# A change to a kernel

A Trainium2 kernel in Tile for eight cores. Each change is traced through the code before it is run; then its result is given, and at the end why.

## The kernel

This version passes the check below. Lines that stand in the diff are not repeated here, as marked.

~~~python
import numpy as np
import concourse.bass as bass
import concourse.tile as tile
from concourse import mybir
from concourse.kernels.custom_comms.mesh import tile_mesh_allgather_device
F = mybir.dt.float32
B = mybir.dt.bfloat16
H = mybir.dt.float16
I32 = mybir.dt.int32
ACT = mybir.ActivationFunctionType
OP = mybir.AluOpType
# ... lines 12 to 19 stand in the diff
    ident = np.eye(128)
    ustrict = (i[:, None] < i[None, :]).astype(np.float64)
    rm = np.zeros((128, 128))
    for e in range(128):
        j = e % 8
        if j < 4:
            rm[e + 4, e] = -1.0
        else:
# ... lines 28 to 50 stand in the diff
    for p in prevs:
# ... lines 52 to 305 stand in the diff
        op = pp.tile([128, 16, 9], F, name="op", tag="b")
        for h in range(16):
            for i in range(2):
                nc.tensor.matmul(op[:, h, :], lhsT=Ps[i][:, h, :], rhs=va[:, qb + i, h, :], start=(i == 0), stop=(i == 1))
        rd = dp.tile([128, 16], F, name="rd", bufs=2)
# ... lines 311 to 317 stand in the diff
        nc.vector.tensor_copy(oT[:], oTp[:])
        ao = pp.tile([128, 128], F, name="ao", tag="b")
        nc.tensor.matmul(ao[:], lhsT=oT[:], rhs=k.woT[:], start=True, stop=True)
        nc.vector.tensor_tensor(b1[:, qb, :], ao[:], zr[:, qb, :], OP.add)
        st2 = dp.tile([128, 6], F, name="st2", bufs=2)
# ... lines 323 to 341 stand in the diff
            nc.tensor.matmul(fp[:, c, :], lhsT=k.w1T[:, c, :], rhs=h2T[:, qb, :], start=True, stop=False)
# ... lines 343 to 353 stand in the diff
    out = outs[0]
# ... lines 355 to 362 stand in the diff
        k.wp, k.dp = wp, dp
        class PP:
# ... lines 365 to 400 stand in the diff
        def load_experts(lo, hi):
# ... lines 402 to 440 stand in the diff
        nc.vector.tensor_tensor(k.Wr_c[:], Wr[:], wm[:], OP.subtract)
        k.Wr_hi = wp.tile([128, 8], B, name="Wr_hi")
# ... lines 443 to 487 stand in the diff
        tile_mesh_allgather_device(tc, every[:], xo[:].rearrange("p b d -> p (b d)"), "R p f -> S p R f", replica_groups=[list(range(8))])
        nc.sync.dma_start(out=out[0].rearrange("(r p b) d -> p r (b d)", p=128, b=2), in_=every[:])
~~~

## The check

Each version is built for the chip and then run in the instruction-level simulator with its race detector on. The run must end, and the outputs must be finite and agree with the reference within bounds. A version can fail by a data race, a semaphore race, a deadlock, NaN or inf, wrong values, a read of memory that it has not written, or a refusal by the build. The simulator fills memory that was never written with NaN and refuses most reads of bytes that still belong to an earlier tile. Tile gives a tile its slot at its first write; tiles of one tag take their slots in the order in which the code first writes them, while other ready work may be reordered; a deadlock over slots is found when the kernel is built.

## Change 1, to the kernel above

~~~diff
--- before.py
+++ after.py
@@ -12,8 +12,11 @@
 AX = mybir.AxisListType
 EPS = 1e-5
 WINDOW = 125
+CAP = 64
+NS = 7 * CAP
+RT8 = float(np.sqrt(8.0))
 def input_shard_spec():
-    return {}
+    return {"L0_attn_x": (None, ("core_a", "core_b", "hbm"), None)}
 def _consts():
     import ml_dtypes
     i = np.arange(128)
@@ -28,23 +31,24 @@
             rm[e - 4, e] = 1.0
     own = ((i[None, :] - i[:, None] >= 0) & (i[None, :] - i[:, None] < WINDOW)).astype(np.float64)
     prev = ((i[None, :] + 128 - i[:, None]) < WINDOW).astype(np.float64)
+    hd = i // 8
+    before = (hd // 4) * 4 + (hd % 4 + 3) % 4
+    bdrot = (hd[:, None] == before[None, :]).astype(np.float64)
+    c1 = np.concatenate([ident, ustrict], 1).astype(ml_dtypes.bfloat16)
+    c2 = np.concatenate([rm, own, prev, bdrot], 1).astype(ml_dtypes.bfloat16)
     qm = ((i[:, None] % 32) // 8 == np.arange(4)[None, :]).astype(np.float64)
-    bd = (i[:, None] // 8 == i[None, :] // 8).astype(np.float64)
-    cb = np.concatenate([ident, ustrict, rm, own, prev, bd], 1).astype(ml_dtypes.bfloat16)
-    s8 = (i[:, None] % 32 == 8 * np.arange(4)[None, :]).astype(np.float64)
-    wt = np.tile((8 - np.arange(8))[None, :], (128, 1))
-    cf = np.concatenate([i[:, None], qm, wt, s8], 1).astype(np.float32)
+    even = (qm[:, 0] + qm[:, 2])[:, None]
+    cf = np.concatenate([i[:, None], qm, even, 1.0 - even], 1).astype(np.float32)
     inv = 1.0 / 10000.0 ** (np.arange(0, 8, 2) / 8.0)
-    tab = np.zeros((8, 128, 896), np.float64)
+    tab = np.zeros((8, 128, 642), np.float64)
     for c in range(8):
-        t = np.arange(384) + c * 256 - 128
+        t = np.arange(256) + c * 256
         f = t[None, :] * inv[i % 4][:, None]
-        tab[c, :, 0:384] = np.cos(f)
-        tab[c, :, 384:768] = np.sin(f)
-        tab[c, :, 768:896] = prev * (1.0 if c > 0 else 0.0)
-    return cb, cf, tab.astype(np.float16)
-def bcast(ap, shape):
-    return ap.broadcast_to(shape)
+        tab[c, :, 0:256] = np.cos(f)
+        tab[c, :, 256:512] = np.sin(f)
+        tab[c, :, 512:640] = prev * (1.0 if c > 0 else 0.0)
+        tab[c, :, 640:642] = 1.0 if c > 0 else 0.0
+    return c1, c2, cf, tab.astype(np.float16)
 class K:
     pass
 def after(tc, inst, *prevs):
@@ -52,254 +56,246 @@
         if p is not None:
             tc.add_manual_dep(inst.ins, p.ins.name, mybir.DependencyInfo(mybir.DependencyClass.NoSync, mybir.DependencyReason.DATA), reason="issue order")
     return inst
-def moe(k, src, nb, cap, last):
+def moe(k, src, last, mid=None):
     nc, tc, wp, pp, dp = k.nc, k.tc, k.wp, k.pp, k.dp
-    T = nb * 128
-    ns = 7 * cap
     sfx = "_m2" if last else "_m1"
-    per = 128 // cap
-    rows = per * cap
-    ng = (7 + per - 1) // per
-    st = dp.tile([128, nb, 6], F, name="st" + sfx)
-    mv = dp.tile([128, nb, 2], F, name="mv" + sfx)
-    for b in range(nb):
-        nc.vector.bn_stats(st[:, b, :], src[:, b, :])
-    for b in range(nb):
-        nc.vector.bn_aggr(mv[:, b, :], st[:, b, :])
-    lnv = dp.tile([128, nb], F, name="lnv" + sfx)
-    r = dp.tile([128, nb], F, name="r" + sfx)
-    i0 = nc.scalar.activation(lnv[:], mv[:, :, 1], ACT.Ln, bias=k.eps[:, 0:1])
-    after(tc, i0, k.tbl)
-    i1 = nc.scalar.activation(r[:], lnv[:], ACT.Exp, scale=-0.5)
-    k.tbl = after(tc, nc.scalar.preload_act_table(ACT.Silu), i1)
-    L = pp.tile([128, nb, 8], F, name="L", tag="b")
+    st = dp.tile([128, 2, 6], F, name="st" + sfx)
+    mv = dp.tile([128, 2, 2], F, name="mv" + sfx)
+    r = dp.tile([128, 2], F, name="r" + sfx)
     if last:
-        tp = pp.tile([128, T], F, name="tpf", tag="b")
-        xT = dp.tile([128, T], F, name="xTf")
-        for b in range(nb):
-            nc.tensor.transpose(tp[:, b * 128:(b + 1) * 128], src[:, b, :], k.ident_f[:])
-        nc.vector.tensor_copy(xT[:], tp[:])
-        for b in range(nb):
-            nc.tensor.matmul(L[:, b, :], lhsT=xT[:, b * 128:(b + 1) * 128], rhs=k.Wr_c[:], start=True, stop=True)
+        L = k.L
     else:
-        tp = pp.tile([128, T], B, name="tpb", tag="b")
-        xT = dp.tile([128, T], B, name="xTb")
-        for b in range(nb):
+        tp = pp.tile([128, 256], B, name="tpb", tag="b")
+        xT = dp.tile([128, 256], B, name="xTb")
+        for b in range(2):
             nc.tensor.transpose(tp[:, b * 128:(b + 1) * 128], src[:, b, :], k.ident)
         nc.vector.tensor_copy(xT[:], tp[:])
-        for b in range(nb):
+        L = pp.tile([128, 2, 8], F, name="L", tag="b")
+        for b in range(2):
             nc.tensor.matmul(L[:, b, :], lhsT=xT[:, b * 128:(b + 1) * 128], rhs=k.Wr_hi[:], start=True, stop=False)
             nc.tensor.matmul(L[:, b, :], lhsT=xT[:, b * 128:(b + 1) * 128], rhs=k.Wr_lo[:], start=False, stop=True)
-    m = dp.tile([128, nb], F, name="m" + sfx)
-    mb = m[:].unsqueeze(2).broadcast_to([128, nb, 8])
+    m = dp.tile([128, 2], F, name="m" + sfx)
+    mb = m[:].unsqueeze(2).broadcast_to([128, 2, 8])
     nc.vector.reduce_max(m[:], L[:], axis=AX.X)
-    eq = dp.tile([128, nb, 8], F, name="eq" + sfx)
-    nc.vector.tensor_tensor(eq[:], L[:], mb, OP.is_ge)
-    wt = k.wt.unsqueeze(1).broadcast_to([128, nb, 8])
-    nc.vector.tensor_tensor(eq[:], eq[:], wt, OP.mult)
-    m2 = dp.tile([128, nb], F, name="m2" + sfx)
-    nc.vector.reduce_max(m2[:], eq[:], axis=AX.X)
-    oh = dp.tile([128, nb, 8], B, name="oh" + sfx)
-    nc.vector.tensor_tensor(oh[:], wt, m2[:].unsqueeze(2).broadcast_to([128, nb, 8]), OP.is_equal)
-    R = pp.tile([128, nb, 8], F, name="R", tag="b")
-    nc.tensor.matmul(R[:], lhsT=k.ones[0:1, :], rhs=k.base[cap][0:1, 0:nb, :], start=True, stop=False)
-    nc.tensor.matmul(R[:], lhsT=k.ustrict, rhs=oh[:], start=False, stop=(nb == 1))
-    for d in range(1, nb):
-        nc.tensor.matmul(R[:, d:, :], lhsT=k.ones[:], rhs=oh[:, 0:nb - d, :], start=False, stop=(d == nb - 1))
-    sl = dp.tile([128, nb, 8], F, name="sl" + sfx)
+    oh = dp.tile([128, 2, 8], B, name="oh" + sfx)
+    nc.vector.tensor_tensor(oh[:], L[:], mb, OP.is_ge)
+    R = pp.tile([128, 2, 8], F, name="R", tag="b")
+    nc.tensor.matmul(R[:], lhsT=k.ones[0:1, :], rhs=k.base[0:1, 0:2, :], start=True, stop=False)
+    nc.tensor.matmul(R[:], lhsT=k.ustrict, rhs=oh[:], start=False, stop=False)
+    nc.tensor.matmul(R[:, 1, :], lhsT=k.ones[:], rhs=oh[:, 0, :], start=False, stop=True)
+    for b in range(2):
+        nc.vector.bn_stats(st[:, b, :], src[:, b, :])
+    for b in range(2):
+        nc.vector.bn_aggr(mv[:, b, :], st[:, b, :])
+    nc.gpsimd.tensor_scalar(r[:], mv[:, :, 1], EPS, -0.5, OP.add, OP.pow)
+    sl = dp.tile([128, 2, 8], F, name="sl" + sfx)
+    slot = dp.tile([128, 2], F, name="slot" + sfx)
     nc.vector.tensor_tensor(sl[:], oh[:], R[:], OP.mult)
-    slot = dp.tile([128, nb], F, name="slot" + sfx)
     nc.vector.tensor_reduce(slot[:], sl[:], axis=AX.X, op=OP.add)
-    z = dp.tile([128, nb, 128], B, name="z" + sfx)
-    for b in range(nb):
+    z = dp.tile([128, 2, 128], B, name="z" + sfx)
+    for b in range(2):
         nc.vector.tensor_scalar(z[:, b, :], src[:, b, :], mv[:, b, 0:1], r[:, b:b + 1], OP.subtract, OP.mult)
-    zp = pp.tile([128, T], B, name="zp", tag="b")
-    for b in range(nb):
+    P = dp.tile([128, 2, NS], B, name="P" + sfx)
+    for b in range(2):
+        nc.vector.tensor_scalar(P[:, b, :], k.iota_h[:], slot[:, b:b + 1], None, OP.is_equal)
+    zp = pp.tile([128, 256], B, name="zp", tag="b")
+    for b in range(2):
         nc.tensor.transpose(zp[:, b * 128:(b + 1) * 128], z[:, b, :], k.ident)
-    zT = dp.tile([128, T], B, name="zT" + sfx)
+    zT = dp.tile([128, 256], B, name="zT" + sfx)
     after(tc, nc.scalar.copy(zT[:], zp[:]), k.tbl)
-    P = dp.tile([128, nb, ns], B, name="P" + sfx)
-    for b in range(nb):
-        nc.vector.tensor_scalar(P[:, b, :], k.iota_h[:, 0:ns], slot[:, b:b + 1], None, OP.is_equal)
-    xg = pp.tile([128, 2, 512], F, name="xg", tag="a")
-    xs = dp.tile([128, ns], B, name="xs" + sfx)
-    n0 = min(7, 512 // cap)
-    parts = [(0, 0, n0 * cap)] + ([(1, n0 * cap, ns)] if n0 < 7 else [])
-    for pi, lo, hi in parts:
-        for b in range(nb):
-            nc.tensor.matmul(xg[:, pi, 0:hi - lo], lhsT=z[:, b, :], rhs=P[:, b, lo:hi], start=(b == 0), stop=(b == nb - 1))
-    for pi, lo, hi in parts:
-        after(tc, nc.scalar.copy(xs[:, lo:hi], xg[:, pi, 0:hi - lo]), k.tbl)
-    acc = pp.tile([128, nb, 128], F, name="acc", tag="b")
-    opened = [False]
-    def add(out_, lhsT, rhs, stop=False):
-        nc.tensor.matmul(out_, lhsT=lhsT, rhs=rhs, start=not opened[0], stop=stop, skip_group_check=True)
-        opened[0] = True
-    hs = dp.tile([128, 4, T], B, name="hs" + sfx)
-    for c in range(4):
+    xg = pp.tile([128, NS], F, name="xg", tag="b")
+    xs = dp.tile([128, NS], B, name="xs" + sfx)
+    for b in range(2):
+        nc.tensor.matmul(xg[:], lhsT=z[:, b, :], rhs=P[:, b, :], start=(b == 0), stop=(b == 1))
+    after(tc, nc.scalar.copy(xs[:, 0:2 * CAP], xg[:, 0:2 * CAP]), k.tbl)
+    nc.vector.tensor_copy(xs[:, 2 * CAP:], xg[:, 2 * CAP:])
+    hs = dp.tile([128, 4, 256], B, name="hs" + sfx)
+    for cc in range(2):
         a = pp.tile([128, 2, 512], F, name="a", tag="a")
-        nc.tensor.matmul(a[:, 1, 0:T], lhsT=k.Wg_s[:, c::4], rhs=zT[:], start=True, stop=True)
-        nc.tensor.matmul(a[:, 0, 0:T], lhsT=k.Wu_s[:, c::4], rhs=zT[:], start=True, stop=True)
-        s = dp.tile([128, T], B, name="s_sh" + sfx, tag="s" + sfx, bufs=3)
-        after(tc, nc.scalar.activation(s[:], a[:, 1, 0:T], ACT.Silu), k.tbl)
-        nc.vector.scalar_tensor_tensor(hs[:, c, :], s[:], 0.5, a[:, 0, 0:T], OP.mult, OP.mult)
-    tok = (lambda b: slice(b, None, 2)) if last else (lambda b: slice(b * 128, (b + 1) * 128))
-    for b in range(nb):
-        for c in range(4):
-            add(acc[:, b, :], hs[:, c, tok(b)], k.Wd_s[:, c, :])
-    if last:
-        hl = dp.tile([128, 2, 2, 128], B, name="hl")
-        nc.gpsimd.tensor_copy(hl[:, 0], src[:])
-        nc.gpsimd.tensor_tensor(hl[:, 1], src[:], hl[:, 0], OP.subtract)
-        for b in range(2):
-            for i in range(2):
-                for q in range(2):
-                    add(acc[64 * q:64 * q + 64, b, :], k.ident[:, b::2], hl[:, i, q, :])
-    else:
-        add(acc[:], k.ident, src[:])
-    ta = dp.tile([128, nb, 8], F, name="ta" + sfx)
-    tb = dp.tile([128, nb, 8], F, name="tb" + sfx)
+        for half, W in ((1, k.Wg_s), (0, k.Wu_s)):
+            for c in range(2):
+                nc.tensor.matmul(a[:, half, c * 256:(c + 1) * 256], lhsT=W[:, 2 * cc + c::4], rhs=zT[:], start=True, stop=True)
+        s = dp.tile([128, 512], B, name="s" + sfx, tag="s", bufs=3)
+        after(tc, nc.scalar.activation(s[:], a[:, 1, :], ACT.Silu), k.tbl)
+        nc.vector.scalar_tensor_tensor(hs[:, 2 * cc:2 * cc + 2, :].rearrange("p c t -> p (c t)"), s[:], 0.5, a[:, 0, :], OP.mult, OP.mult)
+    ta = dp.tile([128, 2, 8], F, name="ta" + sfx)
+    tb = dp.tile([128, 2, 8], F, name="tb" + sfx)
     nc.vector.tensor_tensor(ta[:], mb, L[:], OP.subtract)
-    nc.gpsimd.tensor_tensor(ta[:], ta[:], r[:].unsqueeze(2).broadcast_to([128, nb, 8]), OP.mult)
+    nc.gpsimd.tensor_tensor(ta[:], ta[:], r[:].unsqueeze(2).broadcast_to([128, 2, 8]), OP.mult)
     after(tc, nc.scalar.activation(tb[:], ta[:], ACT.Tanh, scale=0.5), k.tbl)
     nc.gpsimd.tensor_scalar(ta[:], tb[:], 1.0, None, OP.add)
     nc.vector.reciprocal(ta[:], ta[:])
     nc.gpsimd.tensor_scalar(tb[:], tb[:], -1.0, 1.0, OP.mult, OP.add)
     nc.gpsimd.tensor_tensor(ta[:], ta[:], tb[:], OP.mult)
-    p = dp.tile([128, nb], F, name="p" + sfx)
+    p = dp.tile([128, 2], F, name="p" + sfx)
     nc.vector.tensor_reduce(p[:], ta[:], axis=AX.X, op=OP.add)
-    ph = dp.tile([128, nb], H, name="ph" + sfx)
+    ph = dp.tile([128, 2], H, name="ph" + sfx)
     with nc.allow_low_precision(reason="weight of a bf16 operand"):
         nc.vector.reciprocal(ph[:], p[:])
-    pq = pp.tile([128, 8], F, name="pq", tag="b")
-    for g in range(ng):
-        for b in range(nb):
-            w = min(rows, ns - g * rows)
-            nc.tensor.matmul(pq[0:w, g:g + 1], lhsT=P[:, b, g * rows:g * rows + w], rhs=ph[:, b:b + 1], start=(b == 0), stop=(b == nb - 1))
-    ps = dp.tile([rows, ng], F, name="psl" + sfx)
-    for lo, hi, w in ([(0, ng, rows)] if 7 % per == 0 else [(0, ng - 1, rows), (ng - 1, ng, cap)]):
-        nc.vector.tensor_copy(ps[0:w, lo:hi], pq[0:w, lo:hi])
-    slot_h = dp.tile([128, nb], H, name="sloth" + sfx)
+    slot_h = dp.tile([128, 2], H, name="sloth" + sfx)
     nc.vector.tensor_copy(slot_h[:], slot[:])
-    srow = pp.tile([128, T], F, name="srow", tag="b")
-    for b in range(nb):
+    srow = pp.tile([128, 256], F, name="srow", tag="b")
+    for b in range(2):
         nc.tensor.matmul(srow[:, b * 128:(b + 1) * 128], lhsT=slot_h[:, b:b + 1].broadcast_to([128, 128]), rhs=k.ident, start=True, stop=True)
-    srow_h = dp.tile([128, T], H, name="srowh" + sfx)
+    srow_h = dp.tile([128, 256], H, name="srowh" + sfx)
     nc.vector.tensor_copy(srow_h[:], srow[:])
-    PT = dp.tile([rows, ng, T], B, name="PT" + sfx)
-    for g in range(ng):
-        nc.vector.tensor_scalar(PT[:, g, :], srow_h[0:rows, :], float(g * rows), k.iota_p[0:rows, 0:1], OP.subtract, OP.is_equal)
-    y = dp.tile([rows, ng, 128], B, name="y" + sfx)
-    for g in range(ng):
-        es = list(range(g * per, min(7, g * per + per)))
-        if g % 4 == 0:
-            yp = pp.tile([rows, 4, 128], F, name="yp", tag="b")
-        for e in es:
-            a = pp.tile([128, 2, 512], F, name="a", tag="a")
-            for half, W in ((1, k.Wg), (0, k.Wu)):
+    PT = dp.tile([128, 4, 256], B, name="PT" + sfx)
+    tok = (lambda b: slice(b, None, 2)) if last else (lambda b: slice(b * 128, (b + 1) * 128))
+    acc = [None]
+    opened = [False]
+    def add(out_, lhsT, rhs, stop=False):
+        nc.tensor.matmul(out_, lhsT=lhsT, rhs=rhs, start=not opened[0], stop=stop, skip_group_check=True)
+        opened[0] = True
+    y = dp.tile([128, 4, 128], B, name="y" + sfx)
+    yp = pp.tile([128, 4, 128], F, name="yp", tag="b")
+    for g in range(4):
+        ne = 2 if g < 3 else 1
+        w = ne * CAP
+        a = pp.tile([128, 2, 512], F, name="a", tag="a")
+        for half, W in ((1, k.Wg), (0, k.Wu)):
+            for i in range(ne):
+                e = 2 * g + i
                 for c in range(4):
-                    nc.tensor.matmul(a[:, half, c * cap:(c + 1) * cap], lhsT=W[:, e, c::4], rhs=xs[:, e * cap:(e + 1) * cap], start=True, stop=True)
-            s = dp.tile([128, 4 * cap], B, name="s_e" + sfx, tag="s" + sfx, bufs=3)
-            after(tc, nc.scalar.activation(s[:], a[:, 1, 0:4 * cap], ACT.Silu), k.tbl)
-            h = dp.tile([128, 4 * cap], B, name="h_e" + sfx, tag="h" + sfx, bufs=3)
-            nc.vector.tensor_tensor(h[:], s[:], a[:, 0, 0:4 * cap], OP.mult)
-            o = (e - es[0]) * cap
+                    o = (i * 4 + c) * CAP
+                    nc.tensor.matmul(a[:, half, o:o + CAP], lhsT=W[:, e, c::4], rhs=xs[:, e * CAP:(e + 1) * CAP], start=True, stop=True)
+        s = dp.tile([128, 512], B, name="s" + sfx, tag="s", bufs=3)
+        after(tc, nc.scalar.activation(s[:, 0:4 * w], a[:, 1, 0:4 * w], ACT.Silu), k.tbl)
+        h = dp.tile([128, 512], B, name="h" + sfx, tag="h", bufs=3)
+        nc.vector.tensor_tensor(h[:, 0:4 * w], s[:, 0:4 * w], a[:, 0, 0:4 * w], OP.mult)
+        if g == 0:
+            pq = pp.tile([128, 4], F, name="pq", tag="b")
+            for gg in range(4):
+                for b in range(2):
+                    ww = min(128, NS - 128 * gg)
+                    nc.tensor.matmul(pq[0:ww, gg:gg + 1], lhsT=P[:, b, gg * 128:gg * 128 + ww], rhs=ph[:, b:b + 1], start=(b == 0), stop=(b == 1))
+            ps = dp.tile([128, 4], F, name="psl" + sfx)
+            nc.vector.tensor_copy(ps[:, 0:3], pq[:, 0:3])
+            nc.vector.tensor_copy(ps[0:64, 3:4], pq[0:64, 3:4])
+            acc = pp.tile([128, 2, 128], F, name="acc", tag="b")
+            for b in range(2):
+                for c in range(4):
+                    add(acc[:, b, :], hs[:, c, tok(b)], k.Wd_s[:, c, :])
+            if last:
+                for b in range(2):
+                    for q in range(2):
+                        add(acc[64 * q:64 * q + 64, b, :], k.ident_f[:, b::2], src[:, q, :])
+            else:
+                add(acc[:], k.ident, src[:])
+        nc.vector.tensor_scalar(PT[0:w, g, :], srow_h[0:w, :], float(g * 128), k.iota_p[0:w, 0:1], OP.subtract, OP.is_equal)
+        for i in range(ne):
             for c in range(4):
-                nc.tensor.matmul(yp[o:o + cap, g % 4, :], lhsT=h[:, c * cap:(c + 1) * cap], rhs=k.Wd[:, e, c, :], start=(c == 0), stop=(c == 3))
-        w = len(es) * cap
-        li = nc.scalar.activation(y[0:w, g, :], yp[0:w, g % 4, :], ACT.Copy, scale=ps[0:w, g:g + 1])
+                o = (i * 4 + c) * CAP
+                nc.tensor.matmul(yp[i * CAP:(i + 1) * CAP, g, :], lhsT=h[:, o:o + CAP], rhs=k.Wd[:, 2 * g + i, c, :], start=(c == 0), stop=(c == 3))
+        li = nc.scalar.activation(y[0:w, g, :], yp[0:w, g, :], ACT.Copy, scale=ps[0:w, g:g + 1])
         after(tc, li, k.tbl)
-        for b in range(nb):
-            add(acc[:, b, :], PT[0:w, g, tok(b)], y[0:w, g, :], stop=(g == ng - 1))
+        for b in range(2):
+            add(acc[:, b, :], PT[0:w, g, tok(b)], y[0:w, g, :], stop=(g == 3))
+        if mid and g in mid:
+            mid[g]()
     k.act_last = li
     return acc
 def attention(k, x1):
     nc, tc, wp, pp, dp = k.nc, k.tc, k.wp, k.pp, k.dp
-    st = dp.tile([128, 3, 6], F, name="sta")
-    mv = dp.tile([128, 3, 2], F, name="mva")
-    for b in range(3):
+    st = dp.tile([128, 2, 6], F, name="sta")
+    mv = dp.tile([128, 2, 2], F, name="mva")
+    for b in range(2):
         nc.vector.bn_stats(st[:, b, :], x1[:, b, :])
-    for b in range(3):
         nc.vector.bn_aggr(mv[:, b, :], st[:, b, :])
-    ln1 = dp.tile([128, 3], F, name="ln1")
-    ln2 = dp.tile([128, 3], F, name="ln2")
-    r1 = dp.tile([128, 3], F, name="r1")
-    r12 = dp.tile([128, 3], F, name="r12")
-    after(tc, nc.scalar.activation(ln2[:], mv[:, :, 1], ACT.Ln, bias=k.eps[:, 1:2], scale=1.0 + EPS), k.tbl)
-    nc.scalar.activation(r12[:], ln2[:], ACT.Exp, scale=-0.5)
-    after(tc, nc.scalar.activation(ln1[:], mv[:, :, 1], ACT.Ln, bias=k.eps[:, 0:1]), k.tbl)
-    nc.scalar.activation(r1[:], ln1[:], ACT.Exp, scale=-0.5)
-    zh = dp.tile([128, 3, 128], B, name="zh")
-    for b in range(3):
+    r1 = dp.tile([128, 2], F, name="r1")
+    r12 = dp.tile([128, 2], F, name="r12")
+    nc.gpsimd.tensor_scalar(r12[:], mv[:, :, 1], EPS * EPS / (1.0 + EPS), -0.5, OP.add, OP.pow)
+    nc.gpsimd.tensor_scalar(r1[:], mv[:, :, 1], EPS, -0.5, OP.add, OP.pow)
+    zh = dp.tile([128, 2, 128], B, name="zh")
+    zhp = pp.tile([128, 256], B, name="zhp", tag="b")
+    hT = dp.tile([128, 256], B, name="hT")
+    for b in range(2):
         nc.vector.tensor_scalar(zh[:, b, :], x1[:, b, :], mv[:, b, 0:1], r12[:, b:b + 1], OP.subtract, OP.mult)
-    zhp = pp.tile([128, 384], B, name="zhp", tag="b")
-    for b in range(3):
         nc.tensor.transpose(zhp[:, b * 128:(b + 1) * 128], zh[:, b, :], k.ident)
-    hT = dp.tile([128, 384], B, name="hT")
     nc.vector.tensor_scalar(hT[:], zhp[:], k.vec[:, 0:1], k.vec[:, 1:2], OP.mult, OP.add)
-    kp = pp.tile([128, 2, 512], F, name="kp", tag="a")
+    kp = pp.tile([128, 2, 256], F, name="kp", tag="b")
     for i in range(2):
-        nc.tensor.matmul(kp[:, i, 0:384], lhsT=k.wkT[:, i * 128:i * 128 + 128], rhs=hT[:], start=True, stop=True)
-    qp = pp.tile([128, 2, 512], F, name="qp", tag="a")
+        nc.tensor.matmul(kp[:, i, :], lhsT=k.wkT[:, i * 128:i * 128 + 128], rhs=hT[:], start=True, stop=True)
+    qp = pp.tile([128, 2, 256], F, name="qp", tag="b")
     for i in range(2):
-        nc.tensor.matmul(qp[:, i, 0:256], lhsT=k.wqT[:, i * 128:i * 128 + 128], rhs=hT[:, 128:384], start=True, stop=True)
-    vp = pp.tile([128, 3, 128], F, name="vp", tag="b")
-    for b in range(3):
+        nc.tensor.matmul(qp[:, i, :], lhsT=k.wqT[:, i * 128:i * 128 + 128], rhs=hT[:], start=True, stop=True)
+    vp = pp.tile([128, 2, 128], F, name="vp", tag="b")
+    for b in range(2):
         nc.tensor.matmul(vp[:, b, :], lhsT=hT[:, b * 128:(b + 1) * 128], rhs=k.wvT[:], start=True, stop=True)
-    ksq = dp.tile([128, 384], B, name="ksq")
+    hx = k.hx
+    ksq = dp.tile([128, 256], B, name="ksq")
     qsq = dp.tile([128, 256], B, name="qsq")
-    nc.scalar.activation(ksq[:], kp[:, 0, 0:384], ACT.Square)
-    kab = dp.tile([128, 2, 384], B, name="kab")
-    nc.scalar.copy(kab[:], kp[:, :, 0:384])
-    nc.scalar.activation(qsq[:], qp[:, 0, 0:256], ACT.Square)
-    kn = pp.tile([128, 384], F, name="kn", tag="b")
-    nc.tensor.matmul(kn[:], lhsT=k.hsel, rhs=ksq[:], start=True, stop=True)
-    qn = pp.tile([128, 256], F, name="qn", tag="b")
-    nc.tensor.matmul(qn[:], lhsT=k.hsel, rhs=qsq[:], start=True, stop=True)
-    tab2 = k.tab[:, 0:768].rearrange("p (a t) -> p a t", a=2)
+    after(tc, nc.scalar.activation(ksq[:], kp[:, 0, :], ACT.Square), k.tbl)
+    after(tc, nc.scalar.activation(qsq[:], qp[:, 0, :], ACT.Square), k.tbl)
+    tab2 = k.tab[:, 0:512].rearrange("p (a t) -> p a t", a=2)
+    tk = dp.tile([128, 2, 256], B, name="tk")
+    nc.vector.tensor_tensor(tk[:], kp[:], tab2, OP.mult)
+    kr = dp.tile([128, 256], B, name="kr")
+    nc.vector.tensor_tensor(kr[:, 0:128], tk[:, 0, 0:128], tk[:, 1, 0:128], OP.add)
+    nc.vector.tensor_tensor(hx[:, 0:128], tk[:, 0, 128:256], tk[:, 1, 128:256], OP.add)
+    knqn = pp.tile([128, 2, 2, 128], F, name="knqn", tag="b")
+    kn, qn = knqn[:, 0], knqn[:, 1]
+    nc.tensor.matmul(kn, lhsT=k.bdrot, rhs=ksq[:], start=True, stop=True)
+    nc.tensor.matmul(qn, lhsT=k.bdrot, rhs=qsq[:], start=True, stop=True)
+    after(tc, nc.scalar.copy(hx[:, 128:256], vp[:, 1, :]), k.tbl)
+    kmx = dp.tile([128, 2], F, name="kmx")
+    nc.vector.reduce_max(kmx[:], kn, axis=AX.X)
+    nc.vector.tensor_copy(hx[:, 256:257], kmx[:, 1:2])
+    tile_mesh_allgather_device(tc, k.every[:], hx[:], "R p f -> S p R f", replica_groups=[list(range(8))])
     tq = dp.tile([128, 2, 256], B, name="tq")
-    nc.vector.tensor_tensor(tq[:], qp[:, :, 0:256], tab2[:, :, 128:384], OP.mult)
+    nc.vector.tensor_tensor(tq[:], qp[:], tab2, OP.mult)
     qr = dp.tile([128, 256], B, name="qr")
     nc.vector.tensor_tensor(qr[:], tq[:, 0, :], tq[:, 1, :], OP.add)
-    kmx = dp.tile([128, 1], F, name="kmx")
-    nc.vector.reduce_max(kmx[:], kn[:], axis=AX.X)
-    tk = dp.tile([128, 2, 384], B, name="tk")
-    nc.vector.tensor_tensor(tk[:], kab[:], tab2, OP.mult)
-    kr = dp.tile([128, 384], B, name="kr")
-    nc.vector.tensor_tensor(kr[:], tk[:, 0, :], tk[:, 1, :], OP.add)
-    bnd = dp.tile([128, 256], F, name="bnd")
-    nc.vector.tensor_scalar(bnd[:], qn[:], kmx[:, 0:1], 1e-12, OP.mult, OP.add)
-    nc.scalar.activation(bnd[:], bnd[:], ACT.Ln)
-    nc.scalar.activation(bnd[:], bnd[:], ACT.Exp, scale=0.5)
-    RT8 = float(np.sqrt(8.0))
-    nm = dp.tile([128, 256], B, name="nm")
-    nc.vector.tensor_scalar(nm[:], bnd[:], -1.02, 75.0 * RT8, OP.mult, OP.add)
-    qm = dp.tile([128, 4, 256], B, name="qm")
-    for j in range(4):
-        nc.vector.tensor_scalar(qm[:, j, :], qr[:], k.qmask[:, j:j + 1], None, OP.mult)
+    km = dp.tile([128, 3, 4, 128], B, name="km")
     va = dp.tile([128, 3, 16, 9], B, name="va")
     nc.gpsimd.memset(va[:, :, :, 8:9], 1.0)
-    nc.vector.tensor_copy(va[:, :, :, 0:8], vp[:].rearrange("p b (h d) -> p b h d", d=8))
+    qm = dp.tile([128, 2, 2, 128], B, name="qm")
+    kq = dp.tile([128, 2], F, name="kq")
+    bnd = dp.tile([128, 2, 128], F, name="bnd")
+    nm = dp.tile([128, 2, 128], B, name="nm")
+    def shift(qb):
+        nc.vector.tensor_scalar(bnd[:, qb, :], qn[:, qb, :], kq[:, qb:qb + 1], 1e-12, OP.mult, OP.add)
+        for q, mk in ((0, k.meven), (1, k.modd)):
+            nc.vector.tensor_scalar(qm[:, qb, q, :], qr[:, qb * 128:qb * 128 + 128], mk, None, OP.mult)
+        nc.scalar.activation(bnd[:, qb, :], bnd[:, qb, :], ACT.Ln)
+        nc.scalar.activation(bnd[:, qb, :], bnd[:, qb, :], ACT.Exp, scale=0.5)
+        nc.vector.tensor_scalar(nm[:, qb, :], bnd[:, qb, :], -1.02 / 8.0, 75.0 * RT8 / 8.0, OP.mult, OP.add)
+        for q, mk in ((0, k.modd), (1, k.meven)):
+            nc.vector.scalar_tensor_tensor(qm[:, qb, q, :], nm[:, qb, :], mk, qm[:, qb, q, :], OP.mult, OP.add)
+    def keys(kb, src):
+        for j in range(4):
+            nc.vector.tensor_scalar(km[:, kb, j, :], src, k.qmask[:, j:j + 1], k.qmask[:, (j + 1) % 4:(j + 1) % 4 + 1], OP.mult, OP.add)
+    nc.vector.tensor_tensor(kq[:, 1:2], kmx[:, 0:1], kmx[:, 1:2], OP.max)
+    shift(1)
+    keys(1, kr[:, 0:128])
+    keys(2, hx[:, 0:128])
+    nc.vector.tensor_copy(va[:, 1:3, :, 0:8], vp[:].rearrange("p b (h d) -> p b h d", d=8))
     zr = dp.tile([128, 2, 128], F, name="zr")
     b1 = dp.tile([128, 2, 128], F, name="bb1")
     xb = dp.tile([128, 2, 128], F, name="xb")
+    for b in range(2):
+        nc.vector.tensor_scalar(zr[:, b, :], x1[:, b, :], mv[:, b, 0:1], r1[:, b:b + 1], OP.subtract, OP.mult)
+    x1s = dp.tile([128, 2, 128], F, name="x1s")
+    nc.vector.tensor_copy(x1s[:], x1[:])
     h2T = dp.tile([128, 2, 128], B, name="h2T")
-    fps, fTs = [], []
     lastexp = None
-    for qb in range(2):
+    for qb in (1, 0):
+        if qb == 0:
+            halo = lambda a, b: k.every[:, bass.ds(k.hslot, 1), a:b].rearrange("p a f -> p (a f)")
+            nc.vector.scalar_tensor_tensor(kq[:, 0:1], halo(256, 257), k.hflag, kmx[:, 0:1], OP.mult, OP.max)
+            shift(0)
+            keys(0, halo(0, 128))
+            nc.vector.tensor_copy(va[:, 0, :, 0:8], halo(128, 256).rearrange("p (h d) -> p h d", d=8))
         Ps = []
         for kb in (qb, qb + 1):
             P = dp.tile([128, 16, 128], B, name="Pa", tag="Pa", bufs=4)
-            mask = k.own if kb == qb + 1 else (k.tab[:, 768:896] if qb == 0 else k.prev)
+            mask = k.own if kb == qb + 1 else (k.tab[:, 512:640] if qb == 0 else k.prev)
             for gh in range(2):
                 s = pp.tile([128, 2, 512], F, name="s", tag="a")
                 for gi in range(2):
                     g = gh * 2 + gi
-                    nc.tensor.matmul(s[:, gi, :], lhsT=kr[32 * g:32 * g + 32, kb * 128:(kb + 1) * 128],
-                                     rhs=qm[32 * g:32 * g + 32, :, qb * 128:(qb + 1) * 128], start=True, stop=False, skip_group_check=True)
                     for j in range(4):
-                        nc.tensor.matmul(s[:, gi, j * 128:(j + 1) * 128], lhsT=k.selb[32 * g:32 * g + 32, j, :], rhs=nm[32 * g:32 * g + 32, qb * 128:(qb + 1) * 128],
-                                         start=False, stop=(j == 3), skip_group_check=True)
+                        nc.tensor.matmul(s[:, gi, j * 128:(j + 1) * 128], lhsT=km[32 * g:32 * g + 32, kb, j, :],
+                                         rhs=qm[32 * g:32 * g + 32, qb, j % 2, :], start=True, stop=True)
                 lastexp = nc.scalar.activation(P[:, gh * 8:gh * 8 + 8, :], s[:].rearrange("p a b -> p (a b)").rearrange("p (h q) -> p h q", q=128), ACT.Exp, scale=1.0 / RT8)
                 nc.vector.tensor_tensor(P[:, gh * 8:gh * 8 + 8, :], P[:, gh * 8:gh * 8 + 8, :], mask.unsqueeze(1).broadcast_to([128, 8, 128]), OP.mult)
             Ps.append(P)
@@ -311,7 +307,6 @@
         nc.vector.reciprocal(rd[:], op[:, :, 8])
         o = dp.tile([128, 128], B, name="o", bufs=2)
         nc.vector.tensor_tensor(o[:].rearrange("p (h d) -> p h d", d=8), op[:, :, 0:8], rd[:].unsqueeze(2).broadcast_to([128, 16, 8]), OP.mult)
-        nc.vector.tensor_scalar(zr[:, qb, :], x1[:, qb + 1, :], mv[:, qb + 1, 0:1], r1[:, qb + 1:qb + 2], OP.subtract, OP.mult)
         oTp = pp.tile([128, 128], B, name="oTp", tag="b")
         nc.tensor.transpose(oTp[:], o[:], k.ident)
         oT = dp.tile([128, 128], B, name="oT", bufs=2)
@@ -323,19 +318,22 @@
         mv2 = dp.tile([128, 2], F, name="mv2", bufs=2)
         nc.vector.bn_stats(st2[:], b1[:, qb, :])
         nc.vector.bn_aggr(mv2[:], st2[:])
-        lnb = dp.tile([128, 1], F, name="lnb", bufs=2)
         rb = dp.tile([128, 1], F, name="rb", bufs=2)
-        nc.scalar.activation(lnb[:], mv2[:, 1:2], ACT.Ln, bias=k.eps[:, 0:1])
-        li = nc.scalar.activation(rb[:], lnb[:], ACT.Exp, scale=-0.5)
+        nc.gpsimd.tensor_scalar(rb[:], mv2[:, 1:2], EPS, -0.5, OP.add, OP.pow)
         zb = dp.tile([128, 128], B, name="zb", bufs=2)
         nc.vector.tensor_scalar(zb[:], b1[:, qb, :], mv2[:, 0:1], rb[:, 0:1], OP.subtract, OP.mult)
         zbp = pp.tile([128, 128], B, name="zbp", tag="b")
         nc.tensor.transpose(zbp[:], zb[:], k.ident)
         nc.vector.tensor_scalar(h2T[:, qb, :], zbp[:], k.vec[:, 2:3], k.vec[:, 3:4], OP.mult, OP.add)
-        nc.vector.tensor_tensor(xb[:, qb, :], x1[:, qb + 1, :], b1[:, qb, :], OP.add)
-    k.tbl = after(tc, nc.scalar.preload_act_table(ACT.Gelu), li, lastexp)
+        nc.gpsimd.tensor_tensor(xb[:, qb, :], x1s[:, qb, :], b1[:, qb, :], OP.add)
+    k.tbl = after(tc, nc.scalar.preload_act_table(ACT.Gelu), lastexp)
     x2 = dp.tile([128, 2, 128], F, name="x2")
-    for qb in range(2):
+    k.L = pp.tile([128, 2, 8], F, name="L2", tag="b")
+    for qb in (1, 0):
+        xbp = pp.tile([128, 128], F, name="xbp", tag="b")
+        nc.tensor.transpose(xbp[:], xb[:, qb, :], k.ident_f[:])
+        xbT = dp.tile([128, 128], F, name="xbT", bufs=2)
+        nc.vector.tensor_copy(xbT[:], xbp[:])
         fp = pp.tile([128, 4, 128], F, name="fp", tag="b")
         fT = dp.tile([128, 4, 128], B, name="fT", bufs=2)
         for c in range(4):
@@ -343,11 +341,15 @@
             nc.tensor.matmul(fp[:, c, :], lhsT=k.b1row[0:1, c::4], rhs=k.ones[0:1, :], start=False, stop=True)
         li = after(tc, nc.scalar.activation(fT[:], fp[:], ACT.Gelu), k.tbl)
         fo = pp.tile([128, 128], F, name="fo", tag="b")
+        nc.tensor.matmul(fo[:], lhsT=k.ones[0:1, :], rhs=k.b2s[0:1, :], start=True, stop=False)
+        nc.tensor.matmul(k.L[:, qb, :], lhsT=xbT[:], rhs=k.Wr_c[:], start=True, stop=False)
+        nc.tensor.matmul(k.L[:, qb, :], lhsT=k.ones[0:1, :], rhs=k.b2r[0:1, :], start=False, stop=False)
         for c in range(4):
-            nc.tensor.matmul(fo[:], lhsT=fT[:, c, :], rhs=k.w2T[:, c, :], start=(c == 0), stop=False)
-        nc.tensor.matmul(fo[:], lhsT=k.ones[0:1, :], rhs=k.b2s[0:1, :], start=False, stop=True)
+            nc.tensor.matmul(k.L[:, qb, :], lhsT=fT[:, c, :], rhs=k.w2r[:, c, :], start=False, stop=(c == 3))
+        for c in range(4):
+            nc.tensor.matmul(fo[:], lhsT=fT[:, c, :], rhs=k.w2T[:, c, :], start=False, stop=(c == 3))
         nc.vector.tensor_tensor(x2[:, qb, :], fo[:], xb[:, qb, :], OP.add)
-    k.tbl = after(tc, nc.scalar.preload_act_table_set("natural_log_exp_and_others"), li)
+    k.tbl = after(tc, nc.scalar.preload_act_table(ACT.Silu), li)
     return x2
 def kernel(tc, ins, outs):
     nc = tc.nc
@@ -355,8 +357,9 @@
     k = K()
     k.nc, k.tc = nc, tc
     i_ = {n.replace("L0_attn_", "").replace("L0_ffn_", ""): v[:] for n, v in ins.items()}
-    cb, cf, tab = _consts()
-    cb_d = nc.inline_tensor(cb, name="cst_b")
+    c1, c2, cf, tab = _consts()
+    c1_d = nc.inline_tensor(c1, name="cst_1")
+    c2_d = nc.inline_tensor(c2, name="cst_2")
     cf_d = nc.inline_tensor(cf, name="cst_f")
     tab_d = nc.inline_tensor(tab, name="cst_tab")
     with tc.sbuf_pool(name="w", bufs=1) as wp, tc.sbuf_pool(name="d", bufs=1) as dp, tc.psum_pool(name="ps", bufs=1) as pp0:
@@ -365,36 +368,31 @@
             def tile(self, shape, dt, name, tag):
                 return pp0.tile(shape, dt, name=name, tag=tag, bufs=2 if tag == "a" else 4)
         k.pp = pp = PP()
-        pid = nc.sync.partition_id()
-        off = nc.sync.snap(pid * 256)
-        hoff = nc.sync.snap((pid * 256 + 1920) % 2048)
-        cbt = wp.tile([128, 768], B, name="cbt")
-        nc.scalar.dma_start(out=cbt[:], in_=cb_d[:])
-        k.ident, k.rm2, k.ustrict = cbt[:, 0:128], cbt[:, 256:384], cbt[:, 128:256]
-        k.own, k.prev, k.hsel = cbt[:, 384:512], cbt[:, 512:640], cbt[:, 640:768]
-        x = i_["x"]
-        xt = wp.tile([128, 3, 128], B, name="xt")
-        nc.sync.dma_start(out=xt[:, 1:3, :], in_=x[0, bass.ds(off, 256), :].rearrange("(b p) d -> p b d", p=128))
-        nc.sync.dma_start(out=xt[:, 0, :], in_=x[0, bass.ds(hoff, 128), :])
+        xt = wp.tile([128, 2, 128], B, name="xt")
+        nc.sync.dma_start(out=xt[:], in_=i_["x"][0].rearrange("(b p) d -> p b d", p=128))
+        c1t = wp.tile([128, 256], B, name="c1t")
+        nc.scalar.dma_start(out=c1t[:], in_=c1_d[:])
+        k.ident, k.ustrict = c1t[:, 0:128], c1t[:, 128:256]
+        Wr = wp.tile([128, 8], B, name="Wr")
+        nc.sync.dma_start(out=Wr[:], in_=i_["Wr"])
         k.Wu_s = wp.tile([128, 512], B, name="Wu_s")
         k.Wg_s = wp.tile([128, 512], B, name="Wg_s")
         k.Wd_s = wp.tile([128, 4, 128], B, name="Wd_s")
         nc.scalar.dma_start(out=k.Wg_s[:], in_=i_["Wg_s"])
-        nc.scalar.dma_start(out=k.Wu_s[:], in_=i_["Wu_s"])
-        k.tbl = nc.scalar.preload_act_table_set("natural_log_exp_and_others")
-        Wr = wp.tile([128, 8], B, name="Wr")
-        nc.gpsimd.dma_start(out=Wr[:], in_=i_["Wr"])
-        cft = wp.tile([128, 17], F, name="cft")
+        nc.sync.dma_start(out=k.Wu_s[:], in_=i_["Wu_s"])
+        k.tbl = nc.scalar.preload_act_table(ACT.Silu)
+        cft = wp.tile([128, 7], F, name="cft")
         nc.gpsimd.dma_start(out=cft[:], in_=cf_d[:])
-        k.iota_p, k.qmask, k.wt = cft[:, 0:1], cft[:, 1:5], cft[:, 5:13]
+        k.iota_p, k.qmask, k.meven, k.modd = cft[:, 0:1], cft[:, 1:5], cft[:, 5:6], cft[:, 6:7]
         vrow = wp.tile([6, 128], B, name="vrow")
         k.b1row = wp.tile([1, 512], B, name="b1row")
         br = wp.tile([1, 2, 128], B, name="br")
-        k.selb = wp.tile([128, 4, 128], B, name="selb")
         k.Wu = wp.tile([128, 7, 512], B, name="Wu")
         k.Wg = wp.tile([128, 7, 512], B, name="Wg")
         k.Wd = wp.tile([128, 7, 4, 128], B, name="Wd")
-        k.tab = wp.tile([128, 896], H, name="tab")
+        k.tab = wp.tile([128, 642], H, name="tab")
+        c2t = wp.tile([128, 512], B, name="c2t")
+        k.rm2, k.own, k.prev, k.bdrot = c2t[:, 0:128], c2t[:, 128:256], c2t[:, 256:384], c2t[:, 384:512]
         wsm = {n: wp.tile([128, 128], B, name=n + "_sb") for n in ("wk", "wq", "wv", "wo")}
         w1s = wp.tile([128, 4, 128], B, name="w1s")
         w2s = wp.tile([128, 512], B, name="w2s")
@@ -402,39 +400,34 @@
             nc.sync.dma_start(out=k.Wg[:, lo:hi, :], in_=i_["Wg"][lo:hi].rearrange("e p f -> p e f"))
             nc.sync.dma_start(out=k.Wu[:, lo:hi, :], in_=i_["Wu"][lo:hi].rearrange("e p f -> p e f"))
             nc.sync.dma_start(out=k.Wd[:, lo:hi, :, :], in_=i_["Wd"][lo:hi].rearrange("e (p c) d -> p e c d", c=4))
-        load_experts(0, 1)
+        load_experts(0, 2)
         nc.sync.dma_start(out=k.Wd_s[:], in_=i_["Wd_s"].rearrange("(p c) d -> p c d", c=4))
-        load_experts(1, 3)
-        load_experts(3, 5)
+        load_experts(2, 4)
         for n in ("wk", "wq", "wv", "wo"):
             nc.sync.dma_start(out=wsm[n][:], in_=i_[n])
-        load_experts(5, 7)
+        nc.sync.dma_start(out=c2t[:], in_=c2_d[:])
+        load_experts(4, 6)
+        nc.sync.dma_start(out=w2s[:], in_=i_["w2"])
+        load_experts(6, 7)
+        pid = nc.sync.partition_id()
         nc.sync.dma_start(out=k.tab[:], in_=tab_d[bass.ds(pid, 1), :, :].rearrange("a p f -> (a p) f"))
         nc.sync.dma_start(out=w1s[:], in_=i_["w1"].rearrange("(p c) d -> p c d", c=4))
-        nc.sync.dma_start(out=w2s[:], in_=i_["w2"])
-        k.eps = wp.tile([128, 2], F, name="eps")
-        nc.vector.memset(k.eps[:, 0:1], EPS)
-        nc.vector.memset(k.eps[:, 1:2], EPS * EPS)
+        vpid = nc.vector.partition_id()
+        k.hslot = nc.vector.snap((vpid + 7) % 8)
         k.ones = wp.tile([128, 128], B, name="ones")
         nc.vector.memset(k.ones[:], 1.0)
         mcol = wp.tile([128, 128], B, name="mcol")
         nc.vector.memset(mcol[:], 1.0 / 128.0)
-        k.base = {}
-        for cap in (96, 64):
-            bt = wp.tile([1, 3, 8], B, name="base%d" % cap)
-            for e in range(8):
-                nc.vector.memset(bt[:, :, e:e + 1], float(cap * e) if e < 7 else 16384.0)
-            k.base[cap] = bt
-        k.iota_h = wp.tile([128, 672], H, name="iota_h")
-        nc.gpsimd.iota(k.iota_h[:], pattern=[[1, 672]], base=0, channel_multiplier=0, allow_small_or_imprecise_dtypes=True)
+        k.base = wp.tile([1, 2, 8], B, name="base")
+        for e in range(8):
+            nc.vector.memset(k.base[:, :, e:e + 1], float(CAP * e) if e < 7 else 16384.0)
+        k.iota_h = wp.tile([128, NS], H, name="iota_h")
+        nc.gpsimd.iota(k.iota_h[:], pattern=[[1, NS]], base=0, channel_multiplier=0, allow_small_or_imprecise_dtypes=True)
         for j, n in enumerate(["norm1_w", "norm1_b", "norm2_w", "norm2_b", "ls1", "ls2"]):
             nc.gpsimd.dma_start(out=vrow[j:j + 1, :], in_=i_[n].unsqueeze(0))
         nc.gpsimd.dma_start(out=k.b1row[:], in_=i_["b1"].unsqueeze(0))
         nc.gpsimd.dma_start(out=br[:, 0, :], in_=i_["b2"].unsqueeze(0))
         nc.gpsimd.dma_start(out=br[:, 1, :], in_=i_["ls2"].unsqueeze(0))
-        nc.vector.tensor_copy(k.selb[:], cft[:, 13:17].unsqueeze(2).broadcast_to([128, 4, 128]))
-        k.ident_f = wp.tile([128, 128], F, name="ident_f")
-        nc.vector.tensor_copy(k.ident_f[:], k.ident)
         wm = pp.tile([128, 8], F, name="wm", tag="b")
         nc.tensor.matmul(wm[:], lhsT=mcol[:], rhs=Wr[:], start=True, stop=True)
         k.Wr_c = wp.tile([128, 8], F, name="Wr_c")
@@ -443,45 +436,71 @@
         nc.vector.tensor_copy(k.Wr_hi[:], k.Wr_c[:])
         k.Wr_lo = wp.tile([128, 8], B, name="Wr_lo")
         nc.vector.tensor_tensor(k.Wr_lo[:], k.Wr_c[:], k.Wr_hi[:], OP.subtract)
-        x1 = moe(k, xt, 3, 96, False)
-        k.tbl = after(tc, nc.scalar.preload_act_table_set("natural_log_exp_and_others"), k.act_last)
-        vp_ = pp.tile([128, 6], B, name="vecp", tag="b")
-        nc.tensor.transpose(vp_[:], vrow[:], k.ident[0:6, 0:6])
+        k.ident_f = wp.tile([128, 128], F, name="ident_f")
         k.vec = wp.tile([128, 6], F, name="vec")
-        nc.vector.tensor_copy(k.vec[:], vp_[:])
         k.wkT = wp.tile([128, 256], B, name="wkT")
         k.wqT = wp.tile([128, 256], B, name="wqT")
-        for n, dst in (("wk", k.wkT), ("wq", k.wqT)):
-            t = pp.tile([128, 256], F, name="wtp", tag="b")
-            nc.tensor.matmul(t[:, 0:128], lhsT=wsm[n][:], rhs=k.ident, start=True, stop=True)
-            nc.tensor.matmul(t[:, 128:256], lhsT=wsm[n][:], rhs=k.rm2, start=True, stop=True)
-            nc.scalar.copy(dst[:], t[:])
-        wos = wp.tile([128, 128], B, name="wos")
-        nc.gpsimd.tensor_scalar(wos[:], wsm["wo"][:], k.vec[:, 4:5], None, OP.mult)
         k.wvT = wp.tile([128, 128], B, name="wvT")
         k.woT = wp.tile([128, 128], B, name="woT")
-        for s_, dst in ((wsm["wv"], k.wvT), (wos, k.woT)):
-            t = pp.tile([128, 128], B, name="wtp2", tag="b")
-            nc.tensor.transpose(t[:], s_[:], k.ident)
-            nc.scalar.copy(dst[:], t[:])
-        w2x = wp.tile([128, 512], B, name="w2x")
-        nc.gpsimd.tensor_scalar(w2x[:], w2s[:], k.vec[:, 5:6], None, OP.mult)
         k.w1T = wp.tile([128, 4, 128], B, name="w1T")
         k.w2T = wp.tile([128, 4, 128], B, name="w2T")
+        k.w2r = wp.tile([128, 4, 8], B, name="w2r")
         k.b2s = wp.tile([1, 128], B, name="b2s")
-        nc.gpsimd.tensor_tensor(k.b2s[:], br[:, 0, :], br[:, 1, :], OP.mult)
-        def ffn_weights():
+        k.b2r = wp.tile([1, 8], F, name="b2r")
+        k.hx = wp.tile([128, 386], B, name="hx")
+        k.every = wp.tile([128, 8, 386], B, name="every_h")
+        k.hflag = wp.tile([128, 1], F, name="hflag")
+        def prep1():
+            vp_ = pp.tile([128, 6], B, name="vecp", tag="b")
+            nc.tensor.transpose(vp_[:], vrow[:], k.ident[0:6, 0:6])
+            nc.vector.tensor_copy(k.vec[:], vp_[:])
+            nc.vector.tensor_scalar(k.vec[:, 0:1], k.vec[:, 0:1], float((1.0 + EPS) ** -0.5), None, OP.mult)
+            wos = wp.tile([128, 128], B, name="wos")
+            nc.gpsimd.tensor_scalar(wos[:], wsm["wo"][:], k.vec[:, 4:5], None, OP.mult)
+            for n, dst in (("wk", k.wkT), ("wq", k.wqT)):
+                t = pp.tile([128, 256], F, name="wtp", tag="b")
+                nc.tensor.matmul(t[:, 0:128], lhsT=wsm[n][:], rhs=k.ident, start=True, stop=True)
+                nc.tensor.matmul(t[:, 128:256], lhsT=wsm[n][:], rhs=k.rm2, start=True, stop=True)
+                nc.scalar.copy(dst[:], t[:])
+            t = pp.tile([128, 2, 128], B, name="wtp2", tag="b")
+            nc.tensor.transpose(t[:, 0, :], wsm["wv"][:], k.ident)
+            nc.tensor.transpose(t[:, 1, :], wos[:], k.ident)
+            nc.scalar.copy(k.wvT[:], t[:, 0, :])
+            nc.scalar.copy(k.woT[:], t[:, 1, :])
+            nc.gpsimd.tensor_copy(k.ident_f[:], k.ident)
+            nc.gpsimd.memset(k.hx[:, 256:258], 0.0)
+            nc.gpsimd.tensor_copy(k.hx[:, 258:386], xt[:, 1, :])
+        def prep2():
+            w2x = wp.tile([128, 512], B, name="w2x")
+            nc.gpsimd.tensor_scalar(w2x[:], w2s[:], k.vec[:, 5:6], None, OP.mult)
+            nc.gpsimd.tensor_tensor(k.b2s[:], br[:, 0, :], br[:, 1, :], OP.mult)
+            t = pp.tile([128, 4, 128], B, name="wtp4", tag="b")
+            for c in range(4):
+                nc.tensor.transpose(t[:, c, :], w2x[:, c::4], k.ident)
+            nc.vector.tensor_copy(k.w2T[:], t[:])
             t = pp.tile([128, 4, 128], B, name="wtp3", tag="b")
             for c in range(4):
                 nc.tensor.transpose(t[:, c, :], w1s[:, c, :], k.ident)
             nc.vector.tensor_copy(k.w1T[:], t[:])
-            t = pp.tile([128, 4, 128], B, name="wtp4", tag="b")
+            t = pp.tile([128, 6, 8], F, name="w2rp", tag="b")
             for c in range(4):
-                nc.tensor.transpose(t[:, c, :], w2x[:, c::4], k.ident)
-            nc.vector.tensor_copy(k.w2T[:], t[:])
-        ffn_weights()
+                nc.tensor.matmul(t[:, c, :], lhsT=w2x[:, c::4], rhs=k.Wr_hi[:], start=True, stop=False)
+                nc.tensor.matmul(t[:, c, :], lhsT=w2x[:, c::4], rhs=k.Wr_lo[:], start=False, stop=True)
+            nc.vector.tensor_copy(k.w2r[:], t[:, 0:4, :])
+            b2c = pp.tile([128, 1], F, name="b2c", tag="b")
+            nc.tensor.matmul(b2c[:], lhsT=k.b2s[0:1, :], rhs=k.ones[0:1, 0:1], start=True, stop=True)
+            b2cs = wp.tile([128, 1], F, name="b2cs")
+            nc.vector.tensor_copy(b2cs[:], b2c[:])
+            b2p = pp.tile([1, 8], F, name="b2p", tag="b")
+            nc.tensor.matmul(b2p[:], lhsT=b2cs[:], rhs=k.Wr_c[:], start=True, stop=True)
+            k.b2r = wp.tile([1, 8], B, name="b2rb")
+            nc.vector.tensor_copy(k.b2r[:], b2p[:])
+            nc.vector.tensor_copy(k.hflag[:], k.tab[:, 640:641])
+        x1 = moe(k, xt, False, mid={1: prep1})
+        k.tbl = after(tc, nc.scalar.preload_act_table_set("natural_log_exp_and_others"), k.act_last)
+        prep2()
         x2 = attention(k, x1)
-        acc = moe(k, x2, 2, 64, True)
+        acc = moe(k, x2, True)
         xo = dp.tile([128, 2, 128], B, name="xob")
         nc.vector.tensor_copy(xo[:], acc[:])
         every = wp.tile([128, 8, 256], B, name="every")
~~~

### Trace

1. The diff in order.
 - Constants: `CAP`, `NS` = 448 and `RT8` appear. `x` is sharded over the cores. `cb` splits into `c1`/`c2`, `bdrot` replaces `bd`, `cf` shrinks to 7 columns and `tab` to 642.
 - `moe`: fixed to 2 blocks, 64 slots, 7 experts; two experts per `a` tile; `r` by a GpSimd `pow`; the one-hot directly from `is_ge`; a `mid` hook.
 - `attention`: the halo block is no longer computed locally. `hx` [128,386] is gathered into `k.every`. `km`/`qm` fold the shift into one matmul. `qb` runs 1, then 0.
 - FFN: router logits `k.L` (tag "b") are built beside `fo`.
 - `kernel`: new loads, `prep1`, `prep2`, `hslot`, `hflag`.

2. PSUM space. Tag "a" is 2 slots of [128,2,512] F, or 4 banks; tag "b" is 4 slots of at most 2 KiB, or 4 banks. `xg` is 448 × 4 = 1792 bytes, `yp` 2048, `kp` and `knqn` 2048. All 8 banks are used and nothing is wider than its slot.

3. Do the "b" slots lock in `moe`? First writes run `tpb`, `L`, `R`, `zp`, `xg`, `srow`, `pq`, `acc`, `yp`. `xg` takes the slot freed by the `xT` copy. `srow` needs one more, and `R` ends at `sl`. `pq` ends at the `ps` copies. From then `acc` and `yp` live, leaving two slots. `prep1` at g=1 passes `vecp`, two `wtp` and `wtp2` through them, each evacuated by its own copy. No cycle.

4. Do they lock in `attention`? `x1` is still in PSUM. `zhp` frees at `hT`; then `x1`, `kp`, `qp`, `vp` fill all four. `knqn` needs one. `kp` is read by `ksq` and `tk`, neither of which needs `knqn`, so `kp` frees. `op` comes after `va` has read `vp` and `tq` has read `qp`. `knqn` stays until `shift(0)`, after the qb=1 body, which then has at least two slots even if `x1` were still held; `x1` ends at `zr` and `x1s`. In the FFN the writes go `xbp`, `fp`, `fo`, `L2`. The second trip's `xbp` takes a slot freed by `xbT`, `fT` or `x2`, none of which waits on it. Closed.

5. Accumulation bits. `fo` opens with start=True on the bias; `k.L[:, qb, :]` opens in another bank. The two groups interleave but share no bank. The qb=0 start clears the bits of `L`'s bank after the qb=1 group has stopped, and data survive, as the Trainium skill's PSUM page says bits and not data are cleared. `acc` opens once, with `hs`; block 1 then overwrites on clear bits. The later 64-row adds fall on columns already set. `yp` groups i=0 and i=1 sit at partitions 0 and 64, different quadrants, and each finishes in order. `kn` and `qn` are single matmuls in disjoint columns.

6. Expert arithmetic. g=0: e=0,1, o = (4i+c)·64, so 0 to 511 in each half bank. g=3: ne=1, w=64, 256 columns; Silu, `h`, `PT`, `y` and `ps` all take 0:64 or 0:256. `pq` rows for gg=3: ww = 448−384 = 64, and `ps[0:64, 3:4]` is copied alone. No unwritten byte is read.

7. Does the folded shift compute the same score? `km[j]` holds k in head j's partitions and 1 in head (j+1)%4's. For j=0, `qm[0]` holds q on even heads and `nm` on odd ones, giving q·k plus 8·nm; `nm` carries the 1/8. Head 1's rows need head 0's norm: `before` is (hd%4+3)%4 = 0, so `bdrot` delivers that. For j=3, `qm[1]` puts `nm` in head 0, whose `before` is 3. `kmx` is rotated alike. It agrees.

8. Who writes the halo? `hx[:, 0:128]` is the rotated k of block 1, 128:256 is v, 256 the key bound after a memset of 256:258, and 258:386 is a copy of `xt`. All 386 columns are written before the gather. `hslot` is (pid+7)%8, snapped on the vector engine, and every dynamic `halo` read is a vector operand. Core 0 reads slot 7, but its mask `tab[:, 512:640]` is zero and `hflag` drops that bound. Could exp then overflow to inf × 0? The shifted ceiling is 75 and bf16 overflows near 88; the excess would have to pass 13, which needs a foreign key norm far above the local maximum. Unlikely with normalised rows.

9. Key blocks. kb=1 uses `kr[:, 0:128]`, kb=2 `hx[:, 0:128]`, kb=0 the halo. Only half of `kr` is written and only that half is read. qb=1 uses `prev`/`own`, qb=0 `tab`/`own`. `va[:, 1:3]` comes from `vp`, `va[:, 0]` from the halo.

10. Row tiles. For each gh, `s[:, gi, :]` is one bank, written only by row group g = 2gh+gi. Different row tiles therefore never share a bank within a tile, and slot reuse waits on the exp.

11. Operand legality. GpSimd touches `mv`, `r`, `x1s`, `b1`, `xt`, `wos`, all SBUF. Vector ops with two tensors have at most one in PSUM (`kp` with `tab2`, `fo` with `xb`). The two pointer scalars in `keys` are both F. The Trainium skill does not say whether GpSimd takes `pow`, nor whether fp32 stationary operands may land at partition 64; nothing printed forbids either.

12. Names. `k.b2r` is first an F tile nobody writes, then rebound to `b2rb` in `prep2` before `attention` reads it. `k.ident_f`, `k.vec` and `hflag` are filled in the preps. The norm1 weight absorbs (1+EPS)^-0.5, matching `r12`.

13. Values. `is_ge` without the tie rule differs only on exact ties. Capacity 64 for 256 tokens over 8 choices has mean 32 and deviation about 5.3, so overflow is remote. `w2r` and `b2r` in bf16 add router error of the size `fT` and `w2T` already carry; a few near ties may flip.

14. Two gathers target separate tiles, `every_h` and `every`, so no receive buffer is reused. The helper's body is left out.

15. No fault follows from the printed lines. The riskiest new access is the dynamic `halo` read of `k.every`, closed by the tracked gather write and the vector-owned `hslot`. Residual doubt lies with router precision, the new `pow` and the unseen collective. The forecast is a pass.

Verdict before the run: it passes the check (chance of passing: 70 in 100).

### Result

The version was refused by the build.

~~~text
AssertionError: tensor_scalar on nc.gpsimd: op0=add and op1=pow must each be one of bypass, add, subtract, mult, max, min, is_equal, is_gt, is_ge, is_le, is_lt, the Pool engine's TENSOR_SCALAR op set (neuron-cc: NCC_IXCG966 "Instruction engine check failed (Pool)"; a bit-vector op pair is a Vector-engine-only form there, NCC_IBIR766). not_equal and the bit-vector ops run on nc.vector.tensor_scalar; divide, pow, mod and abs_max on neither engine's tensor_scalar
~~~

## Trying a fix

The message rejects a `tensor_scalar` on `nc.gpsimd` with op0=add and op1=pow: `add` is in the listed set, `pow` is not, and the message adds that `pow` runs on neither engine's `tensor_scalar`. Moving the call to `nc.vector` would therefore not help. The likely first offender is `r` in `moe`. The change put the same pair at four places: `r`, `r12`, `r1` and `rb`. Step 11 doubted `pow` but did not decide it. A repair has to supply (variance + eps) to the power -0.5 at all four. ScalarE's `Ln` with a bias, then `Exp` with scale -0.5, does so; the old form took that bias from the `k.eps` tile that the change removed. Attention already runs under `natural_log_exp_and_others`. To avoid extra table loads, each `moe` should enter with that set and load Silu after its `Exp`; the Gelu load should follow both `rb` chains. `r12` keeps its bias EPS*EPS/(1+EPS), because `k.vec` carries the remaining factor.

~~~diff
--- before.py
+++ after.py
@@ -88,5 +88,9 @@
     for b in range(2):
         nc.vector.bn_aggr(mv[:, b, :], st[:, b, :])
-    nc.gpsimd.tensor_scalar(r[:], mv[:, :, 1], EPS, -0.5, OP.add, OP.pow)
+    lnv = dp.tile([128, 2], F, name="lnv" + sfx)
+    i0 = nc.scalar.activation(lnv[:], mv[:, :, 1], ACT.Ln, bias=k.eps[:, 0:1])
+    after(tc, i0, k.tbl)
+    i1 = nc.scalar.activation(r[:], lnv[:], ACT.Exp, scale=-0.5)
+    k.tbl = after(tc, nc.scalar.preload_act_table(ACT.Silu), i1)
     sl = dp.tile([128, 2, 8], F, name="sl" + sfx)
     slot = dp.tile([128, 2], F, name="slot" + sfx)
@@ -204,6 +208,10 @@
     r1 = dp.tile([128, 2], F, name="r1")
     r12 = dp.tile([128, 2], F, name="r12")
-    nc.gpsimd.tensor_scalar(r12[:], mv[:, :, 1], EPS * EPS / (1.0 + EPS), -0.5, OP.add, OP.pow)
-    nc.gpsimd.tensor_scalar(r1[:], mv[:, :, 1], EPS, -0.5, OP.add, OP.pow)
+    ln1 = dp.tile([128, 2], F, name="ln1")
+    ln2 = dp.tile([128, 2], F, name="ln2")
+    after(tc, nc.scalar.activation(ln2[:], mv[:, :, 1], ACT.Ln, bias=k.eps[:, 1:2]), k.tbl)
+    nc.scalar.activation(r12[:], ln2[:], ACT.Exp, scale=-0.5)
+    after(tc, nc.scalar.activation(ln1[:], mv[:, :, 1], ACT.Ln, bias=k.eps[:, 0:1]), k.tbl)
+    nc.scalar.activation(r1[:], ln1[:], ACT.Exp, scale=-0.5)
     zh = dp.tile([128, 2, 128], B, name="zh")
     zhp = pp.tile([128, 256], B, name="zhp", tag="b")
@@ -278,5 +286,5 @@
     nc.vector.tensor_copy(x1s[:], x1[:])
     h2T = dp.tile([128, 2, 128], B, name="h2T")
-    lastexp = None
+    lastexp, li = None, None
     for qb in (1, 0):
         if qb == 0:
@@ -320,5 +328,7 @@
         nc.vector.bn_aggr(mv2[:], st2[:])
         rb = dp.tile([128, 1], F, name="rb", bufs=2)
-        nc.gpsimd.tensor_scalar(rb[:], mv2[:, 1:2], EPS, -0.5, OP.add, OP.pow)
+        lnb = dp.tile([128, 1], F, name="lnb", bufs=2)
+        nc.scalar.activation(lnb[:], mv2[:, 1:2], ACT.Ln, bias=k.eps[:, 0:1])
+        li = after(tc, nc.scalar.activation(rb[:], lnb[:], ACT.Exp, scale=-0.5), li)
         zb = dp.tile([128, 128], B, name="zb", bufs=2)
         nc.vector.tensor_scalar(zb[:], b1[:, qb, :], mv2[:, 0:1], rb[:, 0:1], OP.subtract, OP.mult)
@@ -327,5 +337,5 @@
         nc.vector.tensor_scalar(h2T[:, qb, :], zbp[:], k.vec[:, 2:3], k.vec[:, 3:4], OP.mult, OP.add)
         nc.gpsimd.tensor_tensor(xb[:, qb, :], x1s[:, qb, :], b1[:, qb, :], OP.add)
-    k.tbl = after(tc, nc.scalar.preload_act_table(ACT.Gelu), lastexp)
+    k.tbl = after(tc, nc.scalar.preload_act_table(ACT.Gelu), li, lastexp)
     x2 = dp.tile([128, 2, 128], F, name="x2")
     k.L = pp.tile([128, 2, 8], F, name="L2", tag="b")
@@ -350,5 +360,5 @@
             nc.tensor.matmul(fo[:], lhsT=fT[:, c, :], rhs=k.w2T[:, c, :], start=False, stop=(c == 3))
         nc.vector.tensor_tensor(x2[:, qb, :], fo[:], xb[:, qb, :], OP.add)
-    k.tbl = after(tc, nc.scalar.preload_act_table(ACT.Silu), li)
+    k.tbl = after(tc, nc.scalar.preload_act_table_set("natural_log_exp_and_others"), li)
     return x2
 def kernel(tc, ins, outs):
@@ -381,5 +391,5 @@
         nc.scalar.dma_start(out=k.Wg_s[:], in_=i_["Wg_s"])
         nc.sync.dma_start(out=k.Wu_s[:], in_=i_["Wu_s"])
-        k.tbl = nc.scalar.preload_act_table(ACT.Silu)
+        k.tbl = nc.scalar.preload_act_table_set("natural_log_exp_and_others")
         cft = wp.tile([128, 7], F, name="cft")
         nc.gpsimd.dma_start(out=cft[:], in_=cf_d[:])
@@ -415,4 +425,7 @@
         vpid = nc.vector.partition_id()
         k.hslot = nc.vector.snap((vpid + 7) % 8)
+        k.eps = wp.tile([128, 2], F, name="eps")
+        nc.vector.memset(k.eps[:, 0:1], EPS)
+        nc.vector.memset(k.eps[:, 1:2], EPS * EPS / (1.0 + EPS))
         k.ones = wp.tile([128, 128], B, name="ones")
         nc.vector.memset(k.ones[:], 1.0)
~~~

No `pow` remains, and the `Ln`/`Exp` form is the one the passing kernel used, with both columns of `k.eps` written before use. The additions are tiny SBUF tiles and no PSUM tile, so the slot order is unchanged. The order edges follow data order and close no cycle. What remains is whatever the early refusal hid: the gather inside attention, the dynamic halo read, the never-written first `b2r` tile and the bf16 router weights. These weigh more than the patch. Chance of passing: 66 in 100.

The patched version passed the check.

The run confirms that the `Ln` and `Exp` form at all four places satisfies the build and the check; nothing ran on a chip. The patch cures the fault for the check. It gives up the change's aim of keeping that step off ScalarE and of entering `moe` with Silu already loaded. The new edge from the first `rb` chain to the second, through `li`, was not tested alone.

## Why change 1 failed

The deciding rule comes from the message: both ops of a Pool `tensor_scalar` must belong to its listed set, and membership in `OP` is not enough. Before the change these lines were protected because the reciprocal square root was issued as two ScalarE activations, so no ALU `pow` was issued. The message names no line; that the `r` line is refused first is likely, since `moe` is traced before `attention`.

On a chip. The build refuses this version, so no program exists and nothing reaches a chip.

On a chip. The build refuses this version, so no program exists and nothing reaches a chip.

The trace in hindsight. Step 11 met the deciding op and closed on "nothing printed forbids either", which is closing on the absence of a rule. Step 15 carried `pow` as residual doubt and still forecast a pass.

The assumption left unchecked was that a member of `OP` is legal in every instruction on every engine. The diff gave the warning: it replaces pairs of `ACT.Ln` and `ACT.Exp` with an op used by no other printed Pool `tensor_scalar`. The op set itself is stated only by the message, so the printed lines could raise the doubt but not settle it.

Step 12's unwritten first `k.b2r` tile was harmless: the patched version keeps it and passes.

To carry over. When a change moves a computation to a new engine and instruction form, check each op of the pair against that engine's op set for that very instruction; `pow` in a `tensor_scalar` is refused on both Pool and Vector, while the accepted version takes the same root with a ScalarE `Ln` and `Exp` and orders the table loads around them.
